# A change to a kernel

A Trainium2 kernel in raw Bass. Each change is traced through the code before it is run; then its result is given, and at the end why.

## The inputs

The reference program's inputs, by name, type and shape:

~~~text
L0_attn_a_x: float32 [4, 1024, 128]
L0_attn_a_W_kv_down: float32 [128, 128]
L0_attn_a_W_k_up: float32 [128, 128]
L0_attn_a_W_v_up: float32 [128, 128]
L0_attn_a_W_q: float32 [128, 128]
L0_attn_a_W_q_rope: float32 [128, 32]
L0_attn_a_W_k_rope: float32 [128, 32]
L0_attn_a_W_o: float32 [128, 128]
L0_attn_b_Wq: float32 [128, 128]
L0_attn_b_Wk: float32 [128, 128]
L0_attn_b_Wv: float32 [128, 128]
L0_ffn_router_w: float32 [8, 128]
L0_ffn_w1: float32 [8, 128, 512]
L0_ffn_b1: float32 [8, 512]
L0_ffn_w2: float32 [8, 512, 128]
L0_ffn_b2: float32 [8, 128]
~~~

## The kernel

This version passes the check below. Parts that the changes do not touch are left out, as marked.

~~~python
from contextlib import ExitStack
import concourse.bass as bass
from concourse import mybir
F32 = mybir.dt.float32
BF16 = mybir.dt.bfloat16
I32, U32 = mybir.dt.int32, mybir.dt.uint32
ALU = mybir.AluOpType
ACT = mybir.ActivationFunctionType
AX = mybir.AxisListType
P = 128
B, T, D = 4, 1024, 128
NC = T // P
HALF = 512
NHALF = T // HALF
CPH = HALF // P
HD = 8
GH = 4
NG = D // HD // GH
STEPS = B * NG
DR = 32
NE, HID = 8, 512
KH = HID // P
# ... lines 23 to 25 left out
NFACT = 5
NM = B * 2
# ... lines 28 to 32 left out
NMAXP = len(MAX_PAIRS)
ROPE_TILE = [(0, 0), (0, 1), (1, 0), (1, 1)]
ROPE_REST = [(0, 2), (2, 0)]
MROW = len(PAIRS) * HD
RROW = 64
NROW = NMAXP * DR
KMAX = NROW + NMAXP * HD
def mk_program(nc, x_in, w_kv_down, w_k_up, w_v_up, w_q, w_q_rope, w_k_rope, w_o, wq_b, wk_b, wv_b,
               router_w, w1, b1, w2, b2, cos2, sin2, out):
    ctx = ExitStack()
    with ctx:
# ... lines 44 to 49 left out
        def sem(name, primed=True):
            names[0] += 1
            if primed and spare_sems:
                made = spare_sems.pop()
            else:
                made = ctx.enter_context(nc.semaphore(f"{name}_{names[0]}"))
            (fresh if primed else bare).append(made)
            return made
# ... lines 58 to 66 left out
        def until(e, semaphore, count):
            e.wait_ge(semaphore, count + (0 if any(semaphore is one for one in bare) else PRIME))
        s_passed = sem("passed", False)
# ... lines 70 to 73 left out
        identb = sb("identb", [P, P], BF16)
        mask_qk = sb("mask_qk", [P, P], BF16)
# ... lines 76 to 107 left out
        bank = [pb(f"bank{i}") for i in range(4)]
        wide = [pb(f"wide{i}_2") for i in range(2)]
# ... lines 110 to 113 left out
        def load():
            s_ld, s_b2, s_c, s_t = sem("loaded"), sem("b2_loaded"), sem("consts"), sem("turned")
            s_i = sem("ints")
# ... lines 117 to 124 left out
            with nc.Block() as block:
                @block.sync
                def _(e):
                    prime(e)
                    for dst, src in loads:
                        e.dma_start(dst, src).then_inc(s_ld, 16)
# ... lines 131 to 162 left out
                def _(e):
# ... lines 164 to 168 left out
                    e.transpose(bank[1][:, 64:64 + NE], rwn[:, :], ident[0:NE, 0:NE]).then_inc(s_t, 1)
# ... lines 170 to 188 left out
        class Norm:
            def __init__(self, buf):
                self.buffers = (buf("xn", [P, NC, D]), buf("xnT", [P, T]), buf("stats", [P, NC, 6]),
                                buf("lnv", [P, 5, NC]))
                self.st, self.var, self.std = sem("ln_stat"), sem("ln_var"), sem("ln_std")
                self.xn, self.tr, self.ev = sem("ln_xn"), sem("ln_tr"), sem("ln_ev")
                self.ch = sem("ln_chain")
            def vector(self, e, b):
# ... lines 197 to 204 left out
                e.tensor_tensor(lnv[:, 2, :], me, mo, ALU.add).then_inc(self.ch, 1)
# ... lines 206 to 211 left out
                e.tensor_tensor(lnv[:, 3, :], lnv[:, 1, :], lnv[:, 3, :], ALU.add).then_inc(self.var, 1)
# ... lines 213 to 233 left out
            def scalar_evac(self, e, b, free, count):
                xn, xnT, stats, lnv = self.buffers
                until(e, free, count)
                for h in range(NHALF):
                    until(e, self.tr, b * NHALF + h + 1)
                    e.activation(xnT[:, h * HALF:(h + 1) * HALF], bank[h][:, :], ACT.Copy).then_inc(self.ev, 1)
        def project(latent):
# ... lines 241 to 247 left out
            s_mm, s_hi, s_r1, s_mid, s_lo = sem("proj"), sem("hi"), sem("resid"), sem("mid"), sem("lo")
            s_c, s_cev = sem("latent"), sem("latent_ev")
            s_rp, s_rt, s_rr, s_rhi, s_rr1, s_rmid, s_rlo = (sem(n) for n in (
                "rope", "rope_prod", "rope_rot", "rope_hi", "rope_r1", "rope_mid", "rope_lo"))
            s_v, s_vev, s_out = sem("v"), sem("v_ev"), sem("parts_out")
# ... lines 253 to 258 left out
            with nc.Block() as block:
# ... lines 260 to 297 left out
                def _(e):
                    with e.Fori(0, B) as b:
                        ln.scalar_std(e, b)
                        ln.scalar_evac(e, b, s_v, b * NHALF)
                        if latent:
                            for h in range(NHALF):
                                until(e, s_c, b * NHALF + h + 1)
                                e.activation(cT[:, h * HALF:(h + 1) * HALF], wide[0][:, h * HALF:(h + 1) * HALF],
                                             ACT.Copy).then_inc(s_cev, 1)
                        until(e, s_out, b * 16 * dma_per_b)
                        for n in range(NQ):
                            t, h = divmod(n, NHALF)
                            until(e, s_mm, b * NQ + n + 1)
                            e.activation(parts[:, t, 0, h * HALF:(h + 1) * HALF], bank[2 + n % 2][:, :],
                                         ACT.Copy).then_inc(s_hi, 1)
                        if latent:
                            for h in range(NHALF):
                                until(e, s_rr, b * NHALF + h + 1)
                                e.activation(rparts[:, 0, h * HALF:(h + 1) * HALF], rot[:, 0, :],
                                             ACT.Copy).then_inc(s_rhi, 1)
                        for h in range(NHALF):
                            until(e, s_v, b * NHALF + h + 1)
                            for c in range(CPH):
                                dst = v_all[:, bass.ds(b, 1), :, h * CPH + c, :].rearrange("p o g d -> p (o g) d")
# ... lines 322 to 325 left out
                def _(e):
                    with e.Fori(0, B) as b:
# ... lines 328 to 337 left out
                        if latent:
                            for h in range(NHALF):
# ... lines 340 to 346 left out
                                e.tensor_tensor(rot[:, 0, :], rot[:, 1, :], rot[:, 2, :], ALU.add).then_inc(s_rr, 1)
# ... lines 348 to 351 left out
                def _(e):
                    with e.Fori(0, B) as b:
# ... lines 354 to 372 left out
                def _(e):
                    prime(e)
                    with e.Fori(0, B) as b:
# ... lines 376 to 378 left out
                                        parts[:, t, :, :]).then_inc(s_out, 16)
                        if latent:
                            until(e, s_rlo, b * NHALF + NHALF)
                            e.dma_start(rope_dram[:, bass.ds(b, 1), :, :].rearrange("n o p t -> p (o n) t"),
                                        rparts[:, :, :]).then_inc(s_out, 16)
# ... lines 384 to 389 stand in the diff
            ttiles = [(J, kc, j, max(0, (kc - J * CPH) * P) if causal else 0) for J in range(NHALF)
                      for kc in range(min(NC, (J + 1) * CPH) if causal else NC) for j in range(GH)]
            NT = len(ttiles)
            s_max_in, s_exp_in, s_row = ([sem(f"{n}{par}") for par in range(2)]
                                         for n in ("max_stack", "exp_stack", "max_rows"))
            s_s, s_sf = sem("score_tile"), sem("score_max")
            s_mt, s_m = sem("max_turned"), sem("max_split")
            s_mch = sem("split_chain")
            s_st, s_p, s_pv = sem("t_tile"), sem("p_tile"), sem("pv")
            s_o, s_oev, s_ot, s_y, s_ych = sem("o"), sem("o_ev"), sem("o_turned"), sem("y"), sem("y_chain")
            s_vs, s_z = sem("v_stage"), sem("stack_init")
            def runs(pairs, t):
                which, found = [pair[t] for pair in pairs], []
                for n, part in enumerate(which):
                    if found:
                        first, count, begin, step = found[-1]
                        if count == 1 and part >= begin:
                            found[-1] = (first, 2, begin, part - begin)
                            continue
                        if count > 1 and part == begin + count * step:
                            found[-1] = (first, count + 1, begin, step)
                            continue
                    found.append((n, 1, part, 0))
# ... lines 413 to 418 left out
            def head_blocks(dst, first_row, pairs, t, s):
# ... lines 420 to 424 left out
            def rope_blocks(dst, first_row, pairs, t, b, heads):
                rows = rope_dram[:, bass.ds(b, 1), t * DR:(t + 1) * DR, :].rearrange("n o r t -> n (o r) t")
                for n, count, begin, step in runs(pairs, t):
                    at = first_row + n * DR
                    if not heads:
                        yield dst[at:at + count * DR, :], parts_of(rows, count, begin, step)
                        continue
                    for i in range(count):
                        src = rows[begin + i * step].rearrange("r (o t) -> r o t", o=1).broadcast_to([DR, GH, T])
                        yield dst[at + i * DR:at + (i + 1) * DR, :, :], src
            def max_loads(s, b, par, rope):
                for t, dst in ((0, q_max[par]), (1, k_max[par])):
                    yield from head_blocks(dst, NROW, MAX_PAIRS, t, s)
                    if rope:
                        yield from rope_blocks(dst, 0, MAX_PAIRS, t, b, True)
            def exp_loads(s, b, par, rope):
                for t, dst, shared in ((0, q_exp[par], q_rope[par]), (1, k_exp[par], k_rope[par])):
                    yield from head_blocks(dst, 0, PAIRS, t, s)
                    if rope:
                        yield from rope_blocks(shared, 0, ROPE_TILE, t, b, False)
                        yield from rope_blocks(dst, RROW, ROPE_REST, t, b, True)
            buf, give_back = of_phase()
            q_exp = [buf(f"q_exp{i}", [P, GH, T], BF16) for i in range(2)]
            k_exp = [buf(f"k_exp{i}", [P, GH, T], BF16) for i in range(2)]
            q_max = [buf(f"q_max{i}", [P, GH, T], BF16) for i in range(2)]
            k_max = [buf(f"k_max{i}", [P, GH, T], BF16) for i in range(2)]
            q_rope = [buf(f"q_rope{i}", [P, T], BF16) for i in range(2)]
            k_rope = [buf(f"k_rope{i}", [P, T], BF16) for i in range(2)]
            vst = [buf(f"vst{i}", [P, NC, GH, 32]) for i in range(2)]
            NPB = 4
            pT = buf("pT", [P, NPB, HALF])
            mx = [buf(f"mx{i}", [P, GH * NC]) for i in range(2)]
            nmr = buf("nmr", [GH * NC, P])
# ... lines 458 to 518 stand in the diff
                            until(e, s_exp_in[par], loaded(s, n_exp))
                            until(e, s_row[par], (s // 2 + 1) * 48)
                        if isinstance(s, int) and s * NT + u < 2:
                            pass
                        else:
                            until(e, s_p, s * NT + u - 1)
                        dst = bank[u % 2][:, q0:HALF]
                        keys = slice(kc * P, (kc + 1) * P)
                        qs = slice(J * HALF + q0, (J + 1) * HALF)
# ... lines 528 to 534 stand in the diff
                        ins.then_inc(s_st, 1)
                    def weigh(s, par, u):
                        J, kc, j, q0 = ttiles[u]
                        if u == 0:
                            until(e, s_vz, 4)
                            until(e, s_vs, s + 1)
                        if u in (0, first + 1):
                            until(e, s_oev, s * NHALF + J)
                        until(e, s_p, s * NT + u + 1)
                        last = kc == (min(NC, (J + 1) * CPH) if causal else NC) - 1
                        ins = e.matmul(bank[2][32 * j:32 * (j + 1), q0:HALF], vst[par][:, kc, j, :],
                                       pT[:, u % NPB, q0:HALF], start=(kc == 0), stop=last,
                                       tile_position=(0, 32 * j), skip_group_check=True)
                        ins.then_inc(s_pv, 1)
                    def turn_max(s, par):
# ... lines 550 to 593 stand in the diff
                        until(e, s_s, s * NS + k + 1)
                        if k == 0 and not (isinstance(s, int) and s < 2):
                            until(e, s_mt, s - 1)
                        e.tensor_reduce(mx[par][:, j * NC + qc:j * NC + qc + 1], wide[k % 2][:, 0:n], AX.X,
                                        ALU.max).then_inc(s_sf, 1)
                    def split_max(s, par):
                        until(e, s_mt, s + 1)
                        if not (isinstance(s, int) and s < 2):
                            until(e, s_row[par], s // 2 * 48)
                        src = bank[3][0:GH * NC, 0:P]
# ... lines 604 to 610 left out
                        e.tensor_tensor(nmp[par][:, 2, :], nmr[:, :], nmp[par][:, 1, :], ALU.subtract).then_inc(s_m, 1)
                    def normalize(s, J):
                        until(e, s_ot, s * NHALF + J + 1)
                        o = bank[3][:, :].rearrange("p (c j r) -> p c j r", c=CPH, j=GH)
                        e.reciprocal(rsum[:, :, :, :], o[:, :, :, HD:HD + 1]).then_inc(s_ych, 1)
                        until(e, s_ych, s * NHALF + J + 1)
                        dst = y_all.rearrange("p b g c d -> p (b g) c d")[:, bass.ds(s, 1), J * CPH:(J + 1) * CPH, :]
                        e.tensor_tensor(dst.rearrange("p o c (j d) -> p (o c) j d", j=GH), o[:, :, :, 0:HD],
                                        rsum[:, :, :, :].broadcast_to([P, CPH, GH, HD]), ALU.mult).then_inc(s_y, 1)
                    def prologue(s, par):
                        for k in range(NS):
                            score(s, par, k)
# ... lines 623 to 672 stand in the diff
                        s = pair * 2
                        for par in range(2):
                            until(e, s_pv, (s + par + 1) * NT)
                            passed(e)
                            stage_v(s + par + 2, par)
                @block.sync
                def _(e):
                    prime(e)
                    def rows(s, par):
                        until(e, s_m, s + 1)
                        for i in range(3):
                            dst = q_exp[par][MROW + i:MROW + i + 1, :, :].rearrange("o j (c q) -> o (j c) q", q=P)
                            e.dma_start(dst, nmp[par][:, i, :]).then_inc(s_row[par], 16)
# ... lines 686 to 694 stand in the diff
                    def next_max(b, g):
                        s = b * NG + g
                        until(e, s_sf, (s + 2) * NS)
                        load(max_loads, s_max_in, s + 3, b + (g + 3) // NG, (g + 3) % 2, (g + 3) % NG < 2)
                    def follow(b, g, last):
                        s, par = b * NG + g, g % 2
                        if not (last and g == 3):
                            rows(s + 1, 1 - par)
                        if not (last and g >= 1):
                            next_max(b, g)
                        if not (last and g >= 2):
                            until(e, s_st, (s + 1) * NT)
                            load(exp_loads, s_exp_in, s + 2, b + g // 2, par, g >= 2)
                    until(e, s_sf, NS)
                    load(max_loads, s_max_in, 2, 0, 0, False)
                    with e.Fori(0, B - 1) as b:
# ... lines 711 to 714 left out
                    for par in range(2):
                        until(e, s_row[par], STEPS // 2 * 48)
            give_back()
        def add_projected():
# ... lines 719 to 721 left out
            s_g, s_t, s_tev, s_mm, s_add = sem("gathered"), sem("turned"), sem("turned_ev"), sem("o_proj"), sem("added")
            with nc.Block() as block:
# ... lines 724 to 752 left out
                def _(e):
                    with e.Fori(0, B) as b:
                        until(e, s_mm, b * NHALF)
                        for h in range(NHALF):
                            until(e, s_t, b * NHALF + h + 1)
                            e.activation(stT[:, h * HALF:(h + 1) * HALF], bank[h][:, :], ACT.Copy).then_inc(s_tev, 1)
                @block.vector
                def _(e):
                    with e.Fori(0, B) as b:
                        for h in range(NHALF):
                            until(e, s_mm, b * NHALF + h + 1)
                            rows = x_sb[:, bass.ds(b * NC + h * CPH, CPH), :]
                            e.tensor_tensor(rows, bank[2 + h][:, :].rearrange("p (c d) -> p c d", c=CPH), rows,
                                            ALU.add).then_inc(s_add, 1)
# ... lines 767 to 776 left out
        def route():
# ... lines 778 to 780 left out
            s_lg, s_lev, s_out = sem("logits"), sem("logits_ev"), sem("rows_out")
            with nc.Block() as block:
# ... lines 783 to 806 left out
                def _(e):
                    with e.Fori(0, B) as b:
# ... lines 809 to 811 left out
                        e.tensor_copy(sc[:, :, bass.ds(b, 1), :].rearrange("p c o e -> p (c o) e"),
                                      bank[2][:, 0:NC * NE].rearrange("p (c e) -> p c e", c=NC)).then_inc(s_lev, 1)
            give_back()
        def choose():
# ... lines 816 to 824 left out
            s_v, s_a, s_t, s_g = sem("choose_v"), sem("choose_exp"), sem("scores_turned"), sem("gates_turned")
            s_gt = sem("gates_back")
            with nc.Block() as block:
# ... lines 828 to 831 left out
                def _(e):
# ... lines 833 to 870 left out
                    then(e.tensor_tensor(cand[:, :], cand[:, :], mask[:, :], ALU.add))
                    e.tensor_tensor(scT[:, :], scT[:, :], cand[:, :], ALU.mult).then_inc(s_g, 1)
                    until(e, s_gt, 1)
                    e.tensor_scalar(slot_of.rearrange("p c r -> p (c r)"), bank[1][:, 0:NC * B * NE], -1.0, None, ALU.add)
                    until(e, s_gt, 2)
                    gates = bank[0][:, 0:NC * B * NE].rearrange("p (c r) -> p c r", c=NC)
# ... lines 877 to 886 left out
                def _(e):
                    until(e, s_v, 5)
                    for c in range(NC):
                        ins = e.transpose(wide[0][0:B * NE, c * P:(c + 1) * P],
                                          sc[:, c, :, :].rearrange("p b e -> p (b e)"), ident[:, :])
                    ins.then_inc(s_t, 1)
                    for n, (to, rows) in enumerate(((bank[1], work), (bank[0], scT))):
# ... lines 894 to 898 left out
            give_back()
        def experts(last):
            buf, give_back = of_phase()
            two = range(2)
            w1b = [buf(f"w1b{i}", [P, HID]) for i in two]
# ... lines 904 to 909 stand in the diff
            gsl = [buf(f"gsl{i}", [P, NM]) for i in two]
            idl = [buf(f"idl{i}", [B * NE, 1], U32) for i in two]
            xg = [buf(f"xg{i}", [P, NM, D]) for i in two]
            yg = [buf(f"yg{i}", [P, NM, D]) for i in two]
            yl = [buf(f"yl{i}", [B * NE, D]) for i in two]
            xgT = buf("xgT", [P, NM * P])
            hT = buf("hT", [P, KH, NM * P])
# ... lines 917 to 920 left out
            s_b, s_bx, s_z = sem("bias"), sem("bias_added"), sem("zeroed")
            s_base, s_w = sem("base_out"), [sem(f"weights{i}") for i in two]
            s_pick, s_pk, s_f, s_ix = sem("picks"), sem("picks_read"), sem("slot_facts"), sem("indices")
            s_g, s_gl, s_sc = [sem(f"gathered{i}", False) for i in two], sem("last_gathered", False), sem("added", False)
            added = lambda ex: ex * (NM + 1) * 16 + 16
            s_tr, s_xev, s_h, s_a = sem("turned"), sem("turned_ev"), sem("hidden"), sem("gelu")
            s_hl, s_al, s_y, s_yev = sem("hidden_last"), sem("gelu_last"), sem("expert_out"), sem("gated")
            s_yl, s_ylev, s_lt, s_ltev = sem("last_out"), sem("last_gated"), sem("last_turned"), sem("last_ev")
            s_back = sem("back")
            NHB = 2 * KH
            facts_ps = wide[1][:, 0:NM * 8].rearrange("p (m f) -> p m f", f=8)
            hl_ps = wide[1][:, HALF:HALF + KH * B * NE]
            yl_ps = wide[1][0:B * NE, HALF + P:HALF + 2 * P]
            rows_of = lambda ap: ap[0:B * T, :].rearrange("(n p) d -> p n d", p=P)
            def run(e, body):
                with e.Fori(0, NE // 2 - 1) as pair:
                    for par in two:
                        body(pair * 2 + par, par, True, True)
                body(NE - 2, 0, False, True)
                body(NE - 1, 1, False, False)
            with nc.Block() as block:
                @block.sync
                def _(e):
# ... lines 944 to 952 left out
                    def body(ex, par, ahead2, ahead1):
                        if ahead2:
                            until(e, s_yl, ex + 1)
                            weights(ex + 2, par)
# ... lines 957 to 964 left out
                def _(e):
# ... lines 966 to 974 left out
                    e.memset(zero[:, :], 0.0).then_inc(s_z, 1)
                    until(e, s_z, 1)
                    e.dma_start(acc_dram[B * T:B * T + B * NE, :], zero[:, :]).then_inc(s_sc, 16)
# ... lines 978 to 981 left out
                    def body(ex, par, ahead2, ahead1):
                        if ahead1:
                            gather(ex + 1, 1 - par)
                        until(e, s_sc, added(ex))
                        for m in range(NM):
                            if m % CPH == 0:
                                until(e, s_yev, ex * 2 + m // CPH + 1)
                                passed(e)
                            e.indirect_dma_start(acc_dram, bass.IndirectOffsetOnAxis(ap=idx[par][:, m:m + 1], axis=0),
                                                 yg[par][:, m, :], None, compute_op=ALU.add).then_inc(s_sc, 16)
                        until(e, s_ylev, ex + 1)
                        passed(e)
                        e.indirect_dma_start(acc_dram, bass.IndirectOffsetOnAxis(ap=idl[par][:, 0:1], axis=0),
                                             yl[par][:, :], None, compute_op=ALU.add).then_inc(s_sc, 16)
                    run(e, body)
                @block.tensor
                def _(e):
# ... lines 999 to 1022 left out
                    def body(ex, par, ahead2, ahead1):
                        until(e, s_g[par], (ex // 2 + 1) * NM * 16)
                        until(e, s_xev, ex * 2)
                        for h in two:
                            for c in range(CPH):
                                ins = e.transpose(bank[h][:, c * P:(c + 1) * P], xg[par][:, h * CPH + c, :], ident[:, :])
                            ins.then_inc(s_tr, 1)
                        until(e, s_w[par], (ex // 2 + 1) * 32)
                        for n in range(NHB):
                            J, k = divmod(n, KH)
                            if k == 0:
                                until(e, s_xev, ex * 2 + J + 1)
                            if not (isinstance(ex, int) and ex * NHB + n < 2):
                                until(e, s_a, ex * NHB + n - 1)
                            e.matmul(wide[0][:, (n % 2) * HALF:(n % 2 + 1) * HALF], w1b[par][:, k * P:(k + 1) * P],
                                     xgT[:, J * HALF:(J + 1) * HALF], start=True, stop=True).then_inc(s_h, 1)
                        until(e, s_ltev, 1)
                        until(e, s_ylev, ex)
                        for k in range(KH):
                            ins = e.matmul(hl_ps[:, k * B * NE:(k + 1) * B * NE], w1b[par][:, k * P:(k + 1) * P],
                                           xlT[:, :], start=True, stop=True)
                        ins.then_inc(s_hl, 1)
                        if ahead2:
                            read_slots(ex + 2)
                        for J in two:
                            until(e, s_a, ex * NHB + (J + 1) * KH)
                            until(e, s_yev, ex * 2 + J - 1 if isinstance(ex, int) and ex == 0 and J == 1 else
                                  (ex * 2 - 1 + J if not (isinstance(ex, int) and ex == 0) else 0))
                            for c in range(CPH):
                                m = J * CPH + c
                                for k in range(KH):
                                    ins = e.matmul(bank[2 + J][:, c * P:(c + 1) * P], hT[:, k, m * P:(m + 1) * P],
                                                   w2b[par][:, k, :], start=(k == 0), stop=(k == KH - 1))
                            ins.then_inc(s_y, 1)
                        until(e, s_al, ex + 1)
                        for k in range(KH):
                            ins = e.matmul(yl_ps, hl[:, k, :], w2b[par][:, k, :], start=(k == 0), stop=(k == KH - 1))
                        ins.then_inc(s_yl, 1)
                    run(e, body)
                @block.scalar
                def _(e):
                    until(e, s_lt, 1)
                    e.activation(xlT[:, :], hl_ps[:, 0:B * NE], ACT.Copy).then_inc(s_ltev, 1)
                    def body(ex, par, ahead2, ahead1):
                        until(e, s_h, ex * NHB)
                        for h in two:
                            until(e, s_tr, ex * 2 + h + 1)
                            e.activation(xgT[:, h * HALF:(h + 1) * HALF], bank[h][:, :], ACT.Copy).then_inc(s_xev, 1)
                        for n in range(NHB):
                            J, k = divmod(n, KH)
                            if k == 0:
                                until(e, s_y, max(0, ex * 2 - 1 + J) if isinstance(ex, int) else ex * 2 - 1 + J)
                            until(e, s_h, ex * NHB + n + 1)
                            passed(e)
                            e.activation(hT[:, k, J * HALF:(J + 1) * HALF], wide[0][:, (n % 2) * HALF:(n % 2 + 1) * HALF],
                                         ACT.Gelu, bias=b1t[:, bass.ds(ex * KH + k, 1)]).then_inc(s_a, 1)
                        until(e, s_hl, ex + 1)
                        until(e, s_yl, ex)
                        passed(e)
                        for k in range(KH):
                            ins = e.activation(hl[:, k, :], hl_ps[:, k * B * NE:(k + 1) * B * NE],
                                               ACT.Gelu, bias=b1t[:, bass.ds(ex * KH + k, 1)])
                        ins.then_inc(s_al, 1)
                    run(e, body)
                @block.vector
                def _(e):
                    def pick(ex):
                        for b in range(B):
                            if not (isinstance(ex, int) and ex == 0):
                                until(e, s_pk, (ex - 1) * B + b + 1)
                            for c in range(NC):
                                ins = e.tensor_scalar(picks[b][:, c, :], slots[:, :],
                                                      slot_of[:, c, bass.ds(b * NE + ex, 1)], None, ALU.is_equal)
# ... lines 1096 to 1110 stand in the diff
                        for h in range(NHALF):
                            until(e, s_b, b * NHALF + h + 1)
                            rows = x_sb[:, b * NC + h * CPH:b * NC + (h + 1) * CPH, :]
# ... lines 1114 to 1124 stand in the diff
                            for c in range(CPH):
                                m = J * CPH + c
                                ins = e.tensor_scalar(yg[par][:, m, :], bank[2 + J][:, c * P:(c + 1) * P],
                                                      gsl[par][:, m:m + 1], None, ALU.mult)
                            ins.then_inc(s_yev, 1)
# ... lines 1130 to 1136 stand in the diff
        project(True)
        attend(True)
        add_projected()
        route()
# ... lines 1141 to 1157 left out
def kernel(**inputs):
# ... lines 1159 to 1165 left out
    for name, a in named:
        arrays[f"in_{name}"] = a
        args.append(nc.dram_tensor(f"in_{name}", a.shape, mybir.dt.from_np(a.dtype), kind="ExternalInput").ap())
    args.append(nc.dram_tensor("out_0", (B, T, D), F32, kind="ExternalOutput").ap())
# ... lines 1170 to 1172 left out
~~~

## The check

Each version is built for the chip and then run in the instruction-level simulator with its race detector on. The run must end, and the outputs must be finite and agree with the reference within bounds. A version can fail by a data race, a semaphore race, a deadlock, NaN or inf, wrong values, a read of memory that it has not written, or a refusal by the build. The simulator fills memory that was never written with NaN and refuses most reads of bytes that still belong to an earlier tile. The race detector takes semaphore waits and drains, with what follows from them, as order. Queue order serves between TensorE's matmuls and transposes, except in the row-tile case below; on another engine it does not order a compute instruction's write after an earlier compute instruction's read, whatever the distance. It also counts as data races, when nothing orders them, two engines on one PSUM bank and 32-partition quadrant, reads included; two matmuls from different row tiles of one tiling mode into one bank and quadrant; and two Pool instructions in which different Q7 cores both read or both write the same 16 partitions, the cores being counted from each operand's start partition. A wait on an engine's compute instruction covers its earlier compute instructions. Most reads of SBUF or PSUM bytes last written under another tensor's name are refused, padding included.

## Change 1, to the kernel above

~~~diff
--- before.py
+++ after.py
@@ -384,6 +384,7 @@
                     until(e, s_out, B * 16 * dma_per_b)
             give_back()
         def attend(causal):
+            KEXP = P if causal else RROW + 32
             scale = float((HD + (DR if causal else 0)) ** -0.5)
             stiles = [(j, qc) for j in range(GH) for qc in range(NC)]
             NS = len(stiles)
@@ -458,61 +459,67 @@
             nmp = [buf(f"nmp{i}", [GH * NC, 3, P], BF16) for i in range(2)]
             o_sb = buf("o_sb", [P, HALF])
             rsum = buf("rsum", [P, CPH, GH, 1])
-            NZ = 2 * 4 + 2 * 2 * 2
+            max_clear = [] if causal else [(m[par], 0, NROW) for par in range(2) for m in (q_max, k_max)]
+            exp_clear = [(q_exp[par], 32, 64) for par in range(2)]
+            exp_clear += [] if causal else [(m[par], RROW, KEXP) for par in range(2) for m in (q_exp, k_exp)]
+            s_zm, s_zo = sem("max_init"), sem("ones_init")
             s_vz = sem("v_init")
             n_max, n_exp = ([sum(1 for _ in loads(0, 0, 0, causal and new)) * 16 for new in (True, False)]
                             for loads in (max_loads, exp_loads))
             def loaded(s, counts):
                 pair = s // 2
                 return (pair // 2 + 1) * counts[0] + (pair + 1) // 2 * counts[1]
-            def events(first, with_s, with_mx):
-                ev, k = [], 0
+            pieces = [(k, h, min(HALF, ((qc + 1) * P if causal else T) - h * HALF))
+                      for k, (j, qc) in enumerate(stiles)
+                      for h in range(((qc + 1) * P - 1) // HALF + 1 if causal else T // HALF)]
+            first = [n for n, t in enumerate(ttiles) if t[0] == 0][-1]
+            def events(with_s):
+                ev, done = [], 0
                 for u in range(NT):
+                    ev.append(("T", u))
                     if with_s:
-                        while k < NS and k * NT < (u + 1) * NS:
-                            ev.append(("S", k))
-                            k += 1
-                    ev.append(("T", u))
-                    if u == first + 1 or u == NT - 1:
-                        ev.append(("OE", 0 if u == first + 1 else 1))
-                    if with_mx and u == 3:
-                        ev.append(("MX", 0))
-                    if u == first + 5 or u == NT - 1:
-                        ev.append(("OT", 0 if u == first + 5 else 1))
+                        want = len(pieces) * (u + 1) // NT + (2 if u in (first, first + 1) else 0)
+                        while done < min(want, len(pieces)) or (done < len(pieces) and u == NT - 1):
+                            ev.append(("S", done))
+                            done += 1
+                        if u == 0 and done == 0:
+                            ev.append(("S", 0))
+                            done = 1
+                    ev += {1: [("OE", 1)], 5: [("OT", 1)], 9: [("MX", 0)], first + 1: [("OE", 0)],
+                           first + 5: [("OT", 0)]}.get(u, [])
                 return ev
-            first = [n for n, t in enumerate(ttiles) if t[0] == 0][-1]
-            def steps(e, prologue, body):
+            def steps(e, prologue, body, epilogue):
                 prologue(0, 0)
                 prologue(1, 1)
-                with e.Fori(0, STEPS // 2 - 1) as pair:
-                    s = pair * 2
-                    body(s, 0, True, True)
-                    body(s + 1, 1, True, True)
+                body(0, 0, True, True)
+                body(1, 1, True, True)
+                with e.Fori(1, STEPS // 2 - 1) as pair:
+                    body(pair * 2, 0, True, True)
+                    body(pair * 2 + 1, 1, True, True)
                 body(STEPS - 2, 0, False, True)
                 body(STEPS - 1, 1, False, False)
+                epilogue()
+            is_first = lambda s: isinstance(s, int) and s == 0
             with nc.Block() as block:
                 @block.tensor
                 def _(e):
-                    until(e, s_z, NZ)
-                    def score(s, par, k):
+                    def score(s, par, piece):
+                        k, h, w = pieces[piece]
                         j, qc = stiles[k]
-                        if k == 0:
+                        last = piece + 1 == len(pieces) or pieces[piece + 1][0] != k
+                        if piece == 0:
                             until(e, s_max_in[par], loaded(s, n_max))
-                        if isinstance(s, int) and s * NS + k < 2:
-                            pass
-                        else:
+                        if h == 0 and not (isinstance(s, int) and s * NS + k < 2):
                             until(e, s_sf, s * NS + k - 1)
-                        n = (qc + 1) * P if causal else T
-                        for h in range((n + HALF - 1) // HALF):
-                            w = min(HALF, n - h * HALF)
-                            diag = causal and h * HALF + w == n
-                            ins = e.matmul(wide[k % 2][:, h * HALF:h * HALF + w],
-                                           q_max[par][0:KMAX, j, qc * P:(qc + 1) * P],
-                                           k_max[par][0:KMAX, j, h * HALF:h * HALF + w], start=True, stop=not diag)
-                            if diag:
-                                ins = e.matmul(wide[k % 2][:, n - P:n], identb[:, :], mask_qk[:, :],
-                                               start=False, stop=True)
-                        ins.then_inc(s_s, 1)
+                        diag = causal and last
+                        ins = e.matmul(wide[k % 2][:, h * HALF:h * HALF + w],
+                                       q_max[par][0:KMAX, j, qc * P:(qc + 1) * P],
+                                       k_max[par][0:KMAX, j, h * HALF:h * HALF + w], start=True, stop=not diag)
+                        if diag:
+                            ins = e.matmul(wide[k % 2][:, h * HALF + w - P:h * HALF + w], identb[:, :],
+                                           mask_qk[:, :], start=False, stop=True)
+                        if last:
+                            ins.then_inc(s_s, 1)
                     def t_score(s, par, u):
                         J, kc, j, q0 = ttiles[u]
                         if u == 0:
@@ -528,7 +535,8 @@
                         if causal:
                             e.matmul(dst, k_rope[par][:, keys], q_rope[par][:, qs], start=True, stop=False)
                         diag = causal and kc >= J * CPH
-                        ins = e.matmul(dst, k_exp[par][:, j, keys], q_exp[par][:, j, qs], start=not causal, stop=not diag)
+                        ins = e.matmul(dst, k_exp[par][0:KEXP, j, keys], q_exp[par][0:KEXP, j, qs],
+                                       start=not causal, stop=not diag)
                         if diag:
                             ins = e.matmul(bank[u % 2][:, q0:q0 + P], identb[:, :], mask_kq[:, :],
                                            start=False, stop=True)
@@ -550,44 +558,44 @@
                         until(e, s_sf, (s + 1) * NS)
                         until(e, s_y, s * NHALF if isinstance(s, int) and s < 1 else (s - 1) * NHALF)
                         e.transpose(bank[3][0:GH * NC, 0:P], mx[par][:, :], ident[:, :]).then_inc(s_mt, 1)
-                    def turn_out(s, J):
+                    def turn_out(s, J, splits):
                         until(e, s_oev, s * NHALF + J + 1)
                         until(e, s_y, s * NHALF + J)
-                        until(e, s_m, s + 1 + (1 if not (isinstance(s, int) and s == STEPS - 1) else 0))
+                        until(e, s_m, splits)
                         for c in range(CPH):
                             ins = e.transpose(bank[3][:, c * P:(c + 1) * P], o_sb[:, c * P:(c + 1) * P], ident[:, :])
                         ins.then_inc(s_ot, 1)
                     def prologue(s, par):
-                        for k in range(NS):
-                            score(s, par, k)
+                        for piece in range(len(pieces)):
+                            score(s, par, piece)
                         if s == 0:
                             turn_max(0, 0)
+                        else:
+                            t_score(0, 0, 0)
+                            t_score(0, 0, 1)
                     def body(s, par, with_s, with_mx):
-                        t_score(s, par, 0)
-                        t_score(s, par, 1)
-                        for what, n in events(first, with_s, with_mx):
+                        for what, n in events(with_s):
                             if what == "S":
                                 score(s + 2, par, n)
                             elif what == "T":
-                                weigh(s, par, n)
                                 if n + 2 < NT:
                                     t_score(s, par, n + 2)
-                            elif what == "MX":
+                                elif with_mx:
+                                    t_score(s + 1, 1 - par, n + 2 - NT)
+                                weigh(s, par, n)
+                            elif what == "MX" and with_mx:
                                 turn_max(s + 1, 1 - par)
-                            elif what == "OT":
-                                turn_out(s, n)
-                    steps(e, prologue, body)
+                            elif what == "OT" and n == 0:
+                                turn_out(s, 0, s + 2 if with_mx else s + 1)
+                            elif what == "OT" and not is_first(s):
+                                turn_out(s - 1, 1, s + 1)
+                    def epilogue():
+                        turn_out(STEPS - 1, 1, STEPS)
+                    steps(e, prologue, body, epilogue)
                 @block.vector
                 def _(e):
                     for par in range(2):
-                        e.memset(q_exp[par][32:64, :, :], 0.0).then_inc(s_z, 1)
-                        e.memset(k_exp[par][32:64, :, :], 1.0).then_inc(s_z, 1)
-                        e.memset(q_exp[par][64:128, :, :], 0.0).then_inc(s_z, 1)
-                        e.memset(k_exp[par][64:128, :, :], 0.0).then_inc(s_z, 1)
-                        for m in (q_max[par], k_max[par]):
-                            for r in (0, 64):
-                                w = 64 if r == 0 else 32
-                                e.memset(m[r:r + w, :, :], 0.0).then_inc(s_z, 1)
+                        e.memset(k_exp[par][32:64, :, :], 1.0).then_inc(s_zo, 1)
                     def score(s, par, k):
                         j, qc = stiles[k]
                         n = (qc + 1) * P if causal else T
@@ -623,50 +631,55 @@
                         if s == 0:
                             split_max(0, 0)
                     def body(s, par, with_s, with_mx):
-                        for what, n in events(first, with_s, with_mx):
-                            if what == "S":
-                                score(s + 2, par, n)
-                            elif what == "MX":
+                        for what, n in events(with_s):
+                            if what == "S" and (n + 1 == len(pieces) or pieces[n + 1][0] != pieces[n][0]):
+                                score(s + 2, par, pieces[n][0])
+                            elif what == "MX" and with_mx:
                                 split_max(s + 1, 1 - par)
-                            elif what == "OT":
-                                normalize(s, n)
-                    steps(e, prologue, body)
+                            elif what == "OT" and n == 0:
+                                normalize(s, 0)
+                            elif what == "OT" and not is_first(s):
+                                normalize(s - 1, 1)
+                    def epilogue():
+                        normalize(STEPS - 1, 1)
+                    steps(e, prologue, body, epilogue)
                 @block.scalar
                 def _(e):
+                    def empty(s, J):
+                        until(e, s_pv, s * NT + (NT if J else first + 1))
+                        if not (isinstance(s, int) and s * NHALF + J == 0):
+                            until(e, s_ot, s * NHALF + J)
+                        e.activation(o_sb[:, :], bank[2][:, :], ACT.Copy).then_inc(s_oev, 1)
                     def body(s, par, with_s, with_mx):
-                        for what, n in events(first, with_s, with_mx):
+                        for what, n in events(with_s):
                             if what == "T":
                                 q0 = ttiles[n][3]
                                 until(e, s_st, s * NT + n + 1)
                                 if not (isinstance(s, int) and s * NT + n < NPB):
-                                    until(e, s_pv, s * NT + n + 1 - NPB if n + 1 > NPB else (s * NT + n + 1 - NPB))
+                                    until(e, s_pv, s * NT + n + 1 - NPB)
                                 e.activation(pT[:, n % NPB, q0:HALF], bank[n % 2][:, q0:HALF], ACT.Exp,
                                              scale=scale).then_inc(s_p, 1)
-                            elif what == "OE":
-                                end = first + 1 if n == 0 else NT
-                                until(e, s_pv, s * NT + end)
-                                if not (isinstance(s, int) and s * NHALF + n == 0):
-                                    until(e, s_ot, s * NHALF + n)
-                                e.activation(o_sb[:, :], bank[2][:, :], ACT.Copy).then_inc(s_oev, 1)
-                    body(0, 0, True, True)
-                    body(1, 1, True, True)
-                    with e.Fori(1, STEPS // 2 - 1) as pair:
-                        s = pair * 2
-                        body(s, 0, True, True)
-                        body(s + 1, 1, True, True)
-                    body(STEPS - 2, 0, False, True)
-                    body(STEPS - 1, 1, False, False)
+                            elif what == "OE" and n == 0:
+                                empty(s, 0)
+                            elif what == "OE" and not is_first(s):
+                                empty(s - 1, 1)
+                    steps(e, lambda s, par: None, body, lambda: empty(STEPS - 1, 1))
                 @block.gpsimd
                 def _(e):
                     def stage_v(s, par):
                         src = v_all.rearrange("p b g c d -> p (b g) c d")[:, bass.ds(s, 1), :, :]
                         e.tensor_copy(vst[par][:, :, :, 0:HD],
                                       src.rearrange("p o c (j d) -> p (o c) j d", j=GH)).then_inc(s_vs, 1)
-                    for v in vst:
+                    for counter, clear in ((s_zm, max_clear), (s_z, exp_clear)):
+                        for n, (stack, r0, r1) in enumerate(clear):
+                            e.memset(stack[r0:r1, :, :].bitcast(U32), 0).then_inc(counter, 1)
+                            until(e, counter, n + 1)
+                    for n, v in enumerate(vst):
                         e.memset(v[:, :, :, :], 0.0).then_inc(s_vz, 1)
-                    until(e, s_vz, 2)
-                    for v in vst:
+                        until(e, s_vz, n + 1)
+                    for n, v in enumerate(vst):
                         e.memset(v[:, :, :, HD:HD + 1], 1.0).then_inc(s_vz, 1)
+                        until(e, s_vz, n + 3)
                     stage_v(0, 0)
                     stage_v(1, 1)
                     with e.Fori(0, STEPS // 2 - 1) as pair:
@@ -686,9 +699,11 @@
                     def load(loads, semaphore, s, b, par, new):
                         for dst, src in loads(s, b, par, causal and new):
                             e.dma_start(dst, src).then_inc(semaphore[par], 16)
-                    until(e, s_z, NZ)
+                    until(e, s_zm, len(max_clear))
                     for par in range(2):
                         load(max_loads, s_max_in, par, 0, par, True)
+                    until(e, s_z, len(exp_clear))
+                    until(e, s_zo, 2)
                     for par in range(2):
                         load(exp_loads, s_exp_in, par, 0, par, True)
                     rows(0, 0)
@@ -904,6 +919,7 @@
             w2b = [buf(f"w2b{i}", [P, KH, D]) for i in two]
             picks = [buf(f"picks{b}", [P, NC, 2 * P], BF16) for b in range(B)]
             idxf = buf("idxf", [P, NM])
+            gpart = buf("gpart", [P, NM])
             fsb = buf("fsb", [P, NM, NFACT])
             s_ch = sem("gate_chain")
             idx = [buf(f"idx{i}", [P, NM], U32) for i in two]
@@ -1096,15 +1112,16 @@
                             ins.then_inc(s_pick, 1)
                     def index(ex, par):
                         until(e, s_pk, (ex + 1) * B)
+                        e.tensor_copy(fsb[:, :, :], facts_ps[:, :, 0:NFACT]).then_inc(s_f, 1)
+                        until(e, s_f, ex + 1)
+                        e.tensor_tensor(idxf[:, :], fsb[:, :, 0], fsb[:, :, 1], ALU.add).then_inc(s_ch, 1)
+                        e.tensor_tensor(gpart[:, :], fsb[:, :, 2], fsb[:, :, 3], ALU.add).then_inc(s_ch, 1)
+                        until(e, s_ch, ex * 2 + 2)
+                    def publish(ex, par):
                         if not (isinstance(ex, int) and ex < 2):
                             until(e, s_sc, added(ex - 1))
                         e.tensor_copy(idl[par][:, :], last_to[:, bass.ds(ex, 1)])
-                        e.tensor_copy(fsb[:, :, :], facts_ps[:, :, 0:NFACT]).then_inc(s_f, 1)
-                        until(e, s_f, ex + 1)
-                        e.tensor_tensor(idxf[:, :], fsb[:, :, 0], fsb[:, :, 1], ALU.add).then_inc(s_ch, 1)
-                        e.tensor_tensor(gsl[par][:, :], fsb[:, :, 2], fsb[:, :, 3], ALU.add).then_inc(s_ch, 1)
-                        until(e, s_ch, ex * 2 + 2)
-                        e.tensor_tensor(gsl[par][:, :], gsl[par][:, :], fsb[:, :, 4], ALU.add)
+                        e.tensor_tensor(gsl[par][:, :], gpart[:, :], fsb[:, :, 4], ALU.add)
                         e.tensor_copy(idx[par][:, :], idxf[:, :]).then_inc(s_ix, 1)
                     pick(0)
                     for b in range(B):
@@ -1114,11 +1131,14 @@
                             e.tensor_tensor(rows, bank[2 + h][:, :].rearrange("p (c d) -> p c d", c=CPH),
                                             rows, ALU.add).then_inc(s_bx, 1)
                     index(0, 0)
+                    publish(0, 0)
                     pick(1)
                     index(1, 1)
+                    publish(1, 1)
                     def body(ex, par, ahead2, ahead1):
                         if ahead2:
                             pick(ex + 2)
+                            index(ex + 2, par)
                         until(e, s_ix, ex + 1)
                         for J in two:
                             until(e, s_y, ex * 2 + J + 1)
@@ -1130,7 +1150,7 @@
                         until(e, s_yl, ex + 1)
                         e.tensor_scalar(yl[par][:, :], yl_ps, last_gate[:, 0:1], None, ALU.mult).then_inc(s_ylev, 1)
                         if ahead2:
-                            index(ex + 2, par)
+                            publish(ex + 2, par)
                     run(e, body)
             give_back()
         load()
~~~

### Trace

1. Hunks in diff order.
 - `KEXP` is 128 (causal) or 96.
 - `max_clear`, `exp_clear`, `s_zm`, `s_zo` replace `NZ`. `pieces` splits score tiles by half. `events` and `steps` are rewritten, and the tensor wait on `s_z` goes.
 - Tensor `score` works per piece (`wide`), and `t_score` slices to `KEXP`.
 - `turn_out` takes `splits` (bank[3]). The next step's first two `t_score` calls move into the current body. The second output half moves to the next body (`o_sb`, bank[2], bank[3]).
 - Vector keeps only the `k_exp` ones memset. Its events and the scalar ones follow the new schedule.
 - Pool does the clears with waits. Sync waits on `s_zm`, then on `s_z` and `s_zo`.
 - In `experts`, `gpart` is added and `index` is split into `index` and `publish`.

2. Are all max-stack rows written before a read? NROW is `NMAXP * DR`. In causal mode `rope_blocks(dst, 0, MAX_PAIRS, t, b, True)` fills NMAXP blocks of 32 rows, which is 0:NROW, and `head_blocks` starts at NROW. The first loads of both parities pass `new=True`. In non-causal mode `max_clear` zeros 0:NROW in all four stacks, and sync waits for 4 on `s_zm` before the DMA. The matmul waits on `s_max_in`, so the removed tensor wait on `s_z` is covered through sync.

3. Exp stacks: the definition of `PAIRS` is left out. The tile and rest lists hold 4 + 2 pairs, which suggests MROW = 48. Causal rope rest fills 64 + 2*32 = 128. `q_exp` rows 32:64 are cleared by Pool and `k_exp` rows 32:64 are set to one by Vector, then the head loads and rows MROW to MROW+2 overwrite. Non-causal clears 64:96 in both and reads 0:96 only. Sync waits for `len(exp_clear)` (2 or 6) and for 2 on `s_zo` before the exp DMAs. Every read row has a writer that precedes `s_exp_in`.

4. Operands of the clears: bf16 rows of T = 1024 elements give 512 words as U32, starting at partition 0, 32 or 64, in SBUF. Each Pool memset is followed by a wait on its own count. The `vst` sequence waits for 1, 2, 3, 4 before `stage_v`. `weigh` needs `s_vz` at 4, which is the number of increments. With an empty `max_clear`, `until(e, s_zm, 0)` asks only for the priming value.

5. `pieces`: causal qc 0..3 give one piece and 4..7 give two, so 12 per head and 48 in all. qc=4, h=1 gives w = 640 - 512 = 128, with the mask at columns 512:640, the same as before. NT = 16 + 32 = 48 and `first` = 15. `want` is u+1, with 18 at u=15 and 19 at u=16, then nothing until u=19, and 48 at u=47. Non-causal has 64 pieces and NT = 64, `first` = 31. The bank wait at `h == 0` covers both halves, since the reduce two tiles back read the whole `wide[k % 2]`. Vector reduces only at a last piece, so `s_s` and `s_sf` still count 32 a step.

6. Can the `t_score` look-ahead lock? In body 0 at n=46 tensor issues t_score(1,1,0), which waits `s_row[1]` at 48. That needs rows(1,1), `s_m` at 2, and split_max(1) at n=9. turn_max(1) needs `s_sf` at 64, finished by the prologue. The exp data of step 1 comes from the first loads. For step 2 in body 1, follow(0) loads it after `s_st` at 48, met by t_score(0,47) at n=45 of body 0. Then rows(2) needs MX at n=9 of body 1. Bank reuse: t_score(s+1,0) waits `s_p` at (s+1)*NT-1, the exp of NT-2, which uses bank[0]. The last body has `with_mx` False and issues none. No cycle appears.

7. Bank[2] across steps: weigh(s,0) waits `s_oev` at 2s, which empty(s-1,1) supplies at scalar event 1. Scalar must first run exp 0 and exp 1 of step s. Both score tiles were issued in the body before, or at the end of the prologue. Tensor's t_score(s,2) needs exp 0 only. empty(s-1,1) waits `s_pv` at s*NT, all issued. At u=16, weigh waits 2s+1. Scalar T(16) needs a tile issued at n=14, and then empty(s,0) runs. Both boundaries are free of a circular wait.

8. Does anything overwrite bank[3] early? Body s order is turn_out(s-1,1) at 5, turn_max(s+1) at 9, turn_out(s,0) at 20 or 36.
 - The first waits `s_m` at s+1 and `s_y` at 2s-1.
 - turn_max waits `s_y` at 2s, so normalize(s-1,1) is over.
 - turn_out(s,0) waits `s_m` at s+2, so split_max(s+1) has read.
 - For turn_max(1) the `s_y` count is 0, yet `s_sf` at 64 follows split_max(0) in the vector queue, and a wait covers earlier ones.
 - The last body passes STEPS, the number of splits, as does the epilogue.

9. SBUF reuse on one engine. `rsum`: reciprocal waits `s_ot`, whose transposes waited on the previous `s_y`. `o_sb`: empty(s,0) waits `s_ot` at 2s and empty(s-1,1) waits 2s-1. `mx[par]`: score(s+2,0) waits `s_mt` at s+1, which is turn_max(s). `pT`: slots repeat every 4 and NT divides by 4, with `s_pv` at s*NT+n-3. The q_exp row DMAs for s+1 follow the `s_st` wait on step s-1 in the previous follow. rows(15) follows the wait at g=1, step 13. These orders all come from semaphores, not the queue.

10. Step coverage: STEPS is 16. Bodies 0 and 1, Fori 1..6, then 14 and 15 give each step once. Half 1 of step 0 is done in body 1, and that of step 15 in the epilogue. Tensor, vector and scalar all skip it at step 0.

11. Experts: index(ex+2) now precedes the output scaling of ex. It waits `s_pk` at (ex+3)*4, from tensor's `read_slots(ex + 2)`. Before that, tensor body ex needs only `s_ylev` at ex, given in the previous vector body, and `s_xev` and `s_a` from scalar, which wait `s_y` and `s_yl` of earlier experts. The gather of ex needs publish(ex), two bodies back. publish(ex+2) waits added(ex+1), which is the scatters through ex, after vector's `s_yev` and `s_ylev`. No cycle is seen.

12. Is `fsb` overwritten while publish(ex+1) reads `fsb[:, :, 4]`? Between them stands pick(ex+2), whose increment tensor awaits before it raises `s_pk` (those lines are left out, though the picks must be read after they are made). Index waits on that `s_pk`, so publish's reads are over. This serves `gpart` and `idxf` too. Their later reads follow the `s_ch` wait at 2ex+2. `gsl[par]` is rewritten only after the scatters of ex.

13. `facts_ps` is in the first bank of `wide[1]`, while `hl_ps` and `yl_ps` lie from column 512 on, the second bank, so the earlier copy meets no concurrent matmul there. The guard inside `read_slots` is left out, but index(ex+2) still precedes pick(ex+3). `gpart` costs 32 bytes a partition.

14. Weighing: no printed line yields a fault. The riskiest new access is fsb/gpart reuse after the split, closed by `until(e, s_pk, (ex + 1) * B)`. For attention it is the carried second half, closed by `until(e, s_oev, s * NHALF + J)`. What remains is the unseen semaphore pool and `PAIRS`. The forecast is a pass.

Verdict before the run: it passes the check (chance of passing: 82 in 100).

### Result

The version passed the check.

## Why change 1 passed

A near version failed with a data race:

~~~text
RaceCondition: Serialization hazard (Pool instruction with Q7 core 0 writing SBUF partitions 32-47 then Pool instruction with Q7 core 2 writing SBUF partitions 32-47): the earlier instruction is Pool instruction #78 and engine Pool is only synchronized with Pool instructions through #76 when the current instruction issues; two Q7 cores both reading, or both writing, the same 16 SBUF partitions at the same time can corrupt data and hang the Pool engine (seen on trn2 hardware). Make the Pool engine wait for the earlier instruction's completion before it issues the current one.
Earlier instruction:
[cut]
~~~

From that version to this one (the hunks that bear on the fault; one other is left out):

~~~diff
--- before.py
+++ after.py
@@ -463,6 +463,5 @@
             exp_clear = [(q_exp[par], 32, 64) for par in range(2)]
             exp_clear += [] if causal else [(m[par], RROW, KEXP) for par in range(2) for m in (q_exp, k_exp)]
-            s_zm = sem("max_init")
-            NZ = 2 + len(exp_clear)
+            s_zm, s_zo = sem("max_init"), sem("ones_init")
             s_vz = sem("v_init")
             n_max, n_exp = ([sum(1 for _ in loads(0, 0, 0, causal and new)) * 16 for new in (True, False)]
@@ -597,5 +596,5 @@
                 def _(e):
                     for par in range(2):
-                        e.memset(k_exp[par][32:64, :, :], 1.0).then_inc(s_z, 1)
+                        e.memset(k_exp[par][32:64, :, :], 1.0).then_inc(s_zo, 1)
                     def score(s, par, k):
                         j, qc = stiles[k]
@@ -672,13 +671,14 @@
                         e.tensor_copy(vst[par][:, :, :, 0:HD],
                                       src.rearrange("p o c (j d) -> p (o c) j d", j=GH)).then_inc(s_vs, 1)
-                    for stack, r0, r1 in max_clear:
-                        e.memset(stack[r0:r1, :, :].bitcast(U32), 0).then_inc(s_zm, 1)
-                    for stack, r0, r1 in exp_clear:
-                        e.memset(stack[r0:r1, :, :].bitcast(U32), 0).then_inc(s_z, 1)
-                    for v in vst:
+                    for counter, clear in ((s_zm, max_clear), (s_z, exp_clear)):
+                        for n, (stack, r0, r1) in enumerate(clear):
+                            e.memset(stack[r0:r1, :, :].bitcast(U32), 0).then_inc(counter, 1)
+                            until(e, counter, n + 1)
+                    for n, v in enumerate(vst):
                         e.memset(v[:, :, :, :], 0.0).then_inc(s_vz, 1)
-                    until(e, s_vz, 2)
-                    for v in vst:
+                        until(e, s_vz, n + 1)
+                    for n, v in enumerate(vst):
                         e.memset(v[:, :, :, HD:HD + 1], 1.0).then_inc(s_vz, 1)
+                        until(e, s_vz, n + 3)
                     stage_v(0, 0)
                     stage_v(1, 1)
@@ -703,5 +703,6 @@
                     for par in range(2):
                         load(max_loads, s_max_in, par, 0, par, True)
-                    until(e, s_z, NZ)
+                    until(e, s_z, len(exp_clear))
+                    until(e, s_zo, 2)
                     for par in range(2):
                         load(exp_loads, s_exp_in, par, 0, par, True)
~~~

The riskiest place is the set of clears moved from Vector to Pool. `exp_clear` begins with `(q_exp[par], 32, 64)`, so its memset starts at partition 32 and core 0 writes partitions 32-47. `e.memset(v[:, :, :, :], 0.0)` starts at partition 0, so core 2 writes 32-47. The message gives the deciding rule: two cores must not both write the same 16 partitions unless Pool has waited for the earlier instruction. The Trainium skill's GPSIMD Engine Reference agrees that consecutive Pool instructions are no barrier between cores.

The near version issued all clears and both `vst` zero memsets with no wait between them. Its message names core 0 and then core 2 on 32-47, with #78 unfinished and Pool synchronized only through #76. The pair is likely a causal `q_exp` clear and a `vst` memset.

`until(e, counter, n + 1)` closes this after each clear, and `until(e, s_vz, n + 1)` and `until(e, s_vz, n + 3)` close the rest. The clear counts mean Pool's own work only because Vector's ones memsets moved to `s_zo`. On the shared `s_z`, Vector increments could have met Pool's wait. Sync now waits for both counters. In the kernel before the change Vector did the clears, and the printed Pool memsets all started at partition 0.

On a chip. No chip run of this version is shown, and a pass in the simulator leaves that open.

The trace in hindsight. Step 4 decided it by noting "Each Pool memset is followed by a wait on its own count". It did not name the hazard of two cores on the same partitions, nor why `s_zo` had to be separate, and step 14 ranked other accesses as riskiest.

Step 11 is false in "tensor body ex needs only s_ylev at ex ... and s_xev and s_a". Before `read_slots(ex + 2)` that body also waits on `s_g[par]`, `s_w[par]` and `s_ltev`. The trace took up the gather afterwards, and the conclusion stands.

Step 5 is also false for the causal call in "the reduce two tiles back read the whole `wide[k % 2]`". That reduce reads `wide[k % 2][:, 0:n]` with `n` at `(qc + 1) * P`, so it may read only part of the tile. The wait on `s_sf` still covers both halves, because it also covers every earlier reduce.

Step 3 rested on a guess at `PAIRS`. Steps 12 and 13 rested partly on the left-out `read_slots`. The pass settles those doubts for the simulator, along with the carried second half and the `fsb` and `gpart` reuse.

To carry over. When memsets move to Pool, work out from each operand's start partition which core writes each 16 partitions, and require a completion wait or a drain between instructions whose cores differ there. Check too that the awaited count cannot be met by another engine's increments.
